# A change to a kernel

A Trainium2 kernel in raw Bass. Each change is traced through the code before it is run; then its result is given, and at the end why.

## The inputs

From the reference program:

~~~python
kernel_name = 'mk_dlrm_tower_d1_rec_r8_28bdd8'
~~~

The reference program's inputs, by name, type and shape:

~~~text
r_dense_t: float32 [512, 256]
ids: int32 [512, 26]
tbl_0: float32 [1250, 64]
tbl_1: float32 [12500, 64]
tbl_2: float32 [12500, 64]
tbl_3: float32 [1250, 64]
tbl_4: float32 [12500, 64]
tbl_5: float32 [1250, 64]
tbl_6: float32 [1250, 64]
tbl_7: float32 [1000, 64]
tbl_8: float32 [1250, 64]
tbl_9: float32 [1250, 64]
tbl_10: float32 [1000, 64]
tbl_11: float32 [1250, 64]
tbl_12: float32 [1250, 64]
tbl_13: float32 [1000, 64]
tbl_14: float32 [1000, 64]
tbl_15: float32 [125000, 64]
tbl_16: float32 [125000, 64]
tbl_17: float32 [1000, 64]
tbl_18: float32 [12500, 64]
tbl_19: float32 [1250, 64]
tbl_20: float32 [1250, 64]
tbl_21: float32 [1000, 64]
tbl_22: float32 [125000, 64]
tbl_23: float32 [12500, 64]
tbl_24: float32 [12500, 64]
tbl_25: float32 [1000, 64]
W_top1: float32 [768, 512]
b_top1: float32 [512]
W_top2: float32 [512, 256]
b_top2: float32 [256]
W_top3: float32 [256, 1]
L0_rec_Wd: float32 [128, 256]
L0_rec_gd: float32 [128]
L0_rec_bd: float32 [128]
L0_rec_Ws: float32 [128, 64]
L0_rec_gs: float32 [128]
L0_rec_bs: float32 [128]
L0_rec_Wsi: float32 [32, 26]
L0_rec_gsi: float32 [32]
L0_rec_bsi: float32 [32]
L0_rec_Wl: float32 [512, 528]
L0_rec_gl: float32 [512]
L0_rec_bl: float32 [512]
~~~

## The kernel

This version passes the check below. Parts that the changes do not touch are left out, as marked.

~~~python
from contextlib import ExitStack
import numpy as np
import concourse.bass as bass
from concourse import mybir
ALU = mybir.AluOpType
ACT = mybir.ActivationFunctionType
AX_X = mybir.AxisListType.X
F32 = mybir.dt.float32
BF16 = mybir.dt.bfloat16
I32 = mybir.dt.int32
P = 128
EPS = 1e-5
B = 512
NF = 26
D = 64
E = 128
PR = 32
DENSE = 256
OUT = 512
KEPT = 384
H1 = 512
H2 = 256
GROUP = 128
NG = B // GROUP
TILES = GROUP * NF // P
PAIRS = TILES // 2
HALF = TILES // 2
QS = 16
QUARTERS = GROUP // QS
BLOCKS = QUARTERS // 2
QUAD = 4 * D
ITEMS = 2 * PR + 3
SLOTS = QS // 4
NB = GROUP // 4
KC = PR // 8
ROW_ONE, ROW_S, ROW_XS = 32, 64, 96
ROWS_X = ROW_XS + 1
# ... lines 38 to 50 left out
LAST_PAIR = [(QS * NF * (c + 1) - 1) // P for c in range(BLOCKS)]
FIRST_PAIR = [QS * NF * c // P for c in range(BLOCKS)]
STEPS = NG * PAIRS
# ... lines 54 to 59 stand in the diff
    return [k] if rest == 0 and 0 <= k < n else []
def quads_at(tick, lag):
    return [k // 2 for k in pairs_at(tick, lag) if k % 2 == 0]
def blocks_at(tick, lag):
    return [BLOCKS * (k // PAIRS) + c for k in pairs_at(tick, lag) for c in range(BLOCKS) if LAST_PAIR[c] == k % PAIRS]
def groups_at(tick, lag, n=NG):
    return [g for g in range(n) if TICKS * PAIRS * (g + 1) + lag == tick]
def gram_entry(p, k):
    i, c = p % PR, KC * (p // PR) + k
    return None if i == c else (i, c) if i > c else (PR - 1 - i, PR - 1 - c)
STACKING = 16 * 4 * 4
# ... lines 71 to 77 stand in the diff
        eng.wait_ge(semaphore, value)
def dlrm_tower(nc, t):
    ctx = ExitStack()
    with ctx:
        def sb(name, shape, dt=F32):
            return ctx.enter_context(nc.sbuf_tensor(name, shape, dt))
        def pb(name, shape):
            return ctx.enter_context(nc.psum_tensor(name, shape, F32))
        def sem(name):
            return ctx.enter_context(nc.semaphore(name))
# ... lines 88 to 102 left out
        T = sb("T", [P, GROUP // 2, ITEMS])
        gram = sb("gram", [P, 2, ITEMS, NB])
        z = [sb(f"z{i}", [P, 2, 4, KC, NB]) for i in range(2)]
        zm = [sb(f"zm{i}", [P, KC, 4, NB]) for i in range(2)]
        zx = [sb(f"zx{i}", [P, 4, NB]) for i in range(2)]
        f_bn = sb("f_bn", [P, 6])
        f_mv = sb("f_mv", [P, 2])
        f_sd = sb("f_sd", [P, 1])
# ... lines 111 to 117 stand in the diff
        wbd = sb("wbd", [P, NSPAN, PR])
        proj_w = sb("proj_w", [P, P + E])
        ident = proj_w[:, 0:P]
# ... lines 121 to 141 left out
        denseT = sb("denseT", [P, DENSE // P, B])
# ... lines 143 to 149 left out
        wl = sb("wl", [P, KC, OUT])
        wlx = sb("wlx", [PR, OUT])
        wl5 = sb("wl5", [P, OUT])
        gb = sb("gb", [P, 4, KC])
        gg = sb("gg", [P, 4, KC])
        sel = sb("sel", [P, 2, KC, PR])
        fold = sb("fold", [P, KC, ROWS_X])
        fold_b = sb("fold_b", [P, KC, PR])
        foldx = sb("foldx", [PR, ROWS_X])
        gbsi = sb("gbsi", [PR, 2])
# ... lines 160 to 166 stand in the diff
        ones = sb("ones", [P, P])
        eps = sb("eps", [P, 1])
        warm = sb("warm", [P, 1])
        TU = [pb(f"tu{i}", [P, 512]) for i in range(NTU)]
        PC = [pb(f"pc{i}", [P, QS, PR]) for i in range(NPC)]
        PY = [pb(f"py{i}", [P, QS, PR]) for i in range(2)]
        PZ = pb("pz", [P, 512])
        PZv = PZ[:, 0:SLOTS * ITEMS].rearrange("p (b c) -> p c b", c=ITEMS)
        PF = pb("pf", [P, 512])
# ... lines 176 to 180 left out
        l_late = sem("l_late")
# ... lines 182 to 193 left out
        m1_done = sem("m1_done")
        m2_done = sem("m2_done")
        m3_done = sem("m3_done")
# ... lines 197 to 211 left out
        gram_ready = sem("gram_ready")
        f_sd_ready = sem("f_sd_ready")
        zT_ready = sem("zT_ready")
        h1_ready = sem("h1_ready")
        h2_ready = sem("h2_ready")
        y_ready = sem("y_ready")
# ... lines 218 to 221 left out
        zx_xs_ready = sem("zx_xs_ready")
        wl5_ready = sem("wl5_ready")
        d1_ready = sem("d1_ready")
# ... lines 225 to 243 left out
        f_bn_ready = sem("f_bn_ready")
        f_mv_ready = sem("f_mv_ready")
        f_r_ready = sem("f_r_ready")
# ... lines 247 to 259 stand in the diff
            row, k, column = of.ap
            return bass.AP(of.tensor, of.offset, [row, (NB * (PR - KC - 2 * KC * r), 2), k, column])
        def layer1(g, m):
            return PF[:, P * m:P * m + P] if g < NG - 1 else [*TU, *(c[:, :, :].rearrange("p b c -> p (b c)") for c in PC)][m][:, 0:P]
        def layer2(g, m):
            return PF[:, P * m:P * m + P] if g < NG - 1 else [PF, PZ][m][:, 0:P]
        def layer3(g):
            return PF[0:1, 0:GROUP] if g < NG - 1 else TU[0][0:1, 0:GROUP]
        block = ctx.enter_context(nc.Block())
        @block.sync
        def _(sp):
            sp.dma_start(index_parts[:, :], t["index_parts"]).then_inc(l_ids, 16)
            sp.dma_start(proj_w[:, :], t["proj_w"]).then_inc(l_proj, 16)
            sp.wait_ge(l_ids, 16)
            sp.dma_start(bias9[:, 0:E], t["bs"].partition_broadcast(P)).then_inc(l_nine, 16)
# ... lines 275 to 281 stand in the diff
                wait_if_any(sp, f_done, g - 1)
                for a in range(4):
                    for r in range(4):
                        sp.dma_start(z[g % 2][PR * r:PR * r + PR, :, a, :, samples], folded(g, a, r, samples)).then_inc(stacked[g % 2], 16)
            for g in range(NG - 1):
                stack(g, slice(0, NB))
            sp.wait_ge(y_ready, NG)
            sp.dma_start(t["out"].rearrange("b one -> one b"), y_row[:, :]).then_inc(stored, 16)
            sp.wait_ge(stored, 16)
        @block.gpsimd
        def _(pool):
            pool.memset(eps[:, :], EPS).then_inc(consts_ready, 1)
            pool.memset(ones[:, :], 1.0).then_inc(consts_ready, 1)
            pool.memset(mbd[:, :], 0.0).then_inc(consts_ready, 1)
            pool.memset(T[:, :, ITEMS - 1:ITEMS], 1.0).then_inc(consts_ready, 1)
            pool.memset(fold[:, :, :], 0.0).then_inc(consts_ready, 1)
            pool.memset(foldx[:, :], 0.0).then_inc(consts_ready, 1)
            for i in range(2):
                pool.memset(zx[i][:, :, :], 0.0).then_inc(consts_ready, 1)
            pool.wait_ge(consts_ready, 8)
            for i in range(2):
                pool.memset(zx[i][ROW_ONE:ROW_ONE + 1, :, :], 1.0).then_inc(consts_ready, 1)
            pool.wait_ge(consts_ready, 10)
            def gather(pairs):
                for pair in pairs:
# ... lines 307 to 309 left out
                    for half in range(2):
                        pool.indirect_dma_start(
                            emb[:, 2 * pair + half, :], None, t["tables"],
                            bass.IndirectOffsetOnAxis(ap=rows_at[:, 2 * g + half, j:j + 1], axis=0),
                        ).then_inc(gathered[pair], 16)
# ... lines 315 to 329 stand in the diff
                for half in range(2):
                    pe.wait_ge(gathered[2 * i + half], 32)
                    if half == 0:
                        wait_if_any(pe, multiplied, i + 1 - NTU)
                    if half == 0 and i == 0:
                        pe.wait_ge(l_proj, 16)
                    if half == 0 and i == 1:
                        pe.wait_ge(mbd_ready, 1)
                    mm = pe.transpose(TU[i % NTU][:, P * half:P * half + P],
                                      emb[:, 4 * i + 2 * half:4 * i + 2 * half + 2, :].rearrange("p t d -> p (t d)"), ident)
                mm.then_inc(t_done, 1)
            def spread_products(i):
# ... lines 342 to 344 left out
                for half in range(2):
                    mm = pe.matmul(TU[i % NTU][:, QUAD + P * half:QUAD + P * half + P],
                                   embT[:, i % 2, P * half:P * half + P], mbd[:, :], start=True, stop=True)
                mm.then_inc(v_done, 1)
            def combine(step):
# ... lines 350 to 353 left out
                of = emb[:, 2 * (g * PAIRS + j):2 * (g * PAIRS + j) + 2, :].rearrange("p t d -> p (t d)")
                for c, col, n, at in pieces(j):
# ... lines 356 to 359 left out
                    mm = pe.matmul(PC[m % NPC][:, :, :].rearrange("p b c -> p (b c)")[:, col:col + n], of,
                                   wbd[:, :, :].rearrange("p b c -> p (b c)")[:, at:at + n],
                                   start=first, stop=col + n == QS * PR, skip_group_check=True)
                    if j == LAST_PAIR[c]:
                        mm.then_inc(c_done, 1)
            def project(m):
# ... lines 366 to 375 left out
                for half in range(2):
                    at = slice(D * half, D * half + D)
                    mm = pe.matmul(PY[half][:, :, :].rearrange("p b c -> p (b c)"), wg[at, :],
                                   cs[at, m % 2, :, :].rearrange("p b c -> p (b c)"),
                                   start=False, stop=True, skip_group_check=True)
                mm.then_inc(y_done, 1)
            def gram_products(m, half):
                pe.wait_ge(T_ready, 2 * m + half + 1)
                if m % BLOCKS == 0 and half == 0:
                    pe.wait_ge(xcol_ready, m // BLOCKS + 1)
                wait_if_any(pe, gram_ready, 2 * m + half)
                at = QS // 2 * (2 * (m % BLOCKS) + half)
                for b in range(SLOTS):
                    for h in range(2):
                        of = T[:, at + 2 * b + h, :]
                        mm = pe.matmul(PZ[2 * PR * h:2 * PR * h + 2 * PR, ITEMS * b:ITEMS * (b + 1)],
                                       of[:, 0:2 * PR], of, start=True, stop=True)
                mm.then_inc(z_done, 1)
            def flat_layer(g, k):
# ... lines 395 to 442 stand in the diff
                    for m in range(H2 // P):
                        for c in range(H1 // P):
# ... lines 445 to 456 stand in the diff
                for c in range(H2 // P):
                    mm = pe.matmul(layer3(g), w3[:, c:c + 1], h2[:, c, :],
                                   start=(c == 0), stop=(c == H2 // P - 1))
                mm.then_inc(m3_done, 1)
            def bias_sums():
                pe.wait_ge(consts_ready, 2)
                pe.wait_ge(wsi_ready, 1)
                pe.matmul(PZ[:, 0:PR], ones[0:NF, :], wsi_rows[0:NF, 0, :], start=True, stop=True).then_inc(sc_done, 1)
            def spread_matrix():
                pe.wait_ge(l_proj, 16)
                pe.wait_ge(wsT_ready, 1)
                pe.transpose(TU[1][:, 0:P], wsT, ident).then_inc(wc_done, 1)
                pe.wait_ge(wc_ready, 1)
                pe.matmul(TU[1][:, P:2 * P], wc[:, :], wc[:, :], start=True, stop=True).then_inc(m_done, 1)
            def x_projected():
                pe.wait_ge(wd_ready, 1)
                pe.wait_ge(l_dense, 32)
                for g in range(NG):
                    for c in range(DENSE // P):
                        mm = pe.matmul(PF[:, E * g:E * g + E], denseT[:, c, GROUP * g:GROUP * (g + 1)], wdT[:, c, :],
                                       start=(c == 0), stop=(c == DENSE // P - 1))
                mm.then_inc(x_done, 1)
            def x_transposes():
                pe.wait_ge(x_rows_ready, 1)
                for g in range(NG):
                    mm = pe.transpose(PF[:, GROUP * g:GROUP * (g + 1)], x_rows[:, g, :], ident)
                mm.then_inc(xt_done, 1)
            def x_sums():
                pe.wait_ge(xT_ready, 1)
# ... lines 486 to 491 stand in the diff
                pe.matmul(PF[0:ROWS_X, :], foldx[:, :], wlx[:, :], start=False, stop=True).then_inc(w5_done, 1)
            for tick in range(START, END):
                for g in groups_at(tick, 41, NG - 2):
                    flat_layer(g, 1)
# ... lines 496 to 525 left out
                for m in blocks_at(tick, 12):
                    gram_products(m, 0)
                for g in groups_at(tick, 45, NG - 2):
# ... lines 529 to 536 stand in the diff
                    flat_layer(g, 0)
                for i in quads_at(tick, -20):
                    transposes(i)
# ... lines 540 to 588 left out
            flat_layer(last - 1, 1)
            flat_layer(last - 1, 2)
            combine(STEPS - 2)
            combine(STEPS - 1)
            flat_layer(last - 1, 3)
            flat_layer(last - 1, 4)
            project(end)
# ... lines 596 to 623 stand in the diff
        def _(act):
            act.wait_ge(consts_ready, 2)
            act.activation(warm[:, :], eps[:, :], ACT.Sqrt)
            act.dma_start(comb_w[:, :], t["comb_w"]).then_inc(l_comb, 16)
            act.dma_start(wdT[:, :, :], t["wdT"]).then_inc(l_dense, 16)
            act.dma_start(denseT[:, :, :], t["denseT"]).then_inc(l_dense, 16)
            def spread_matrix():
                act.wait_ge(wc_done, 1)
                act.activation(wc[:, :], TU[1][:, 0:P], ACT.Copy, scale=float(E) ** -0.5).then_inc(wc_ready, 1)
# ... lines 633 to 635 left out
                act.activation(mbd[D:P, D:P], TU[1][D:P, P + D:2 * P], ACT.Copy).then_inc(mbd_ready, 1)
            def embT_copy(i):
                act.wait_ge(t_done, i + 1)
                act.activation(embT[:, i % 2, :], TU[i % NTU][:, 0:QUAD], ACT.Copy).then_inc(embT_ready, 1)
            def u_spread(i):
                act.wait_ge(u_ms_ready, i + 1)
                act.activation(u_sd[:, i % 2, :], u_ms[:, i % 2, :], ACT.Sqrt).then_inc(u_sd_ready, 1)
            def c_copy(m):
                act.wait_ge(c_done, m + 1)
                wait_if_any(act, y_done, m - 1)
                act.activation(cs[:, m % 2, :, :], PC[m % NPC][:, :, :], ACT.Copy).then_inc(cs_ready, 1)
            def y_square(m):
                act.wait_ge(y_done, m + 1)
                for half in range(2):
                    act.activation(ysq[:, half, :, :], PY[half][:, :, :], ACT.Square,
                                   scale=float(PR) ** -0.5).then_inc(ysq_ready, 1)
            def y_spread(m):
                act.wait_ge(y_ms_ready, 2 * m + 2)
                act.activation(y_sd[:, m % 2, :, :], y_ms[:, m % 2, :, :], ACT.Sqrt, bias=eps[:, :]).then_inc(y_sd_ready, 1)
            def gram_copy(m, half):
                g, q = m // BLOCKS, 2 * (m % BLOCKS) + half
                act.wait_ge(z_done, 2 * m + half + 1)
                wait_if_any(act, stacked[g % 2], STACKING * (g // 2))
                act.activation(gram[:, g % 2, :, SLOTS * q:SLOTS * (q + 1)], PZv,
                               ACT.Copy).then_inc(gram_ready, 1)
            def x_columns(g):
                wait_if_any(act, z_done, g * QUARTERS)
                act.activation(T[:, :, 2 * PR:2 * PR + 2].rearrange("p (b h) s -> p b h s", h=2),
                               xT[:, GROUP * g:GROUP * (g + 1)].rearrange("p (h s b) -> p b h s", h=2, s=2), ACT.Copy).then_inc(xcol_ready, 1)
            def x_sums_copy(g):
# ... lines 666 to 668 left out
                act.activation(zx[g % 2][ROW_XS:ROW_XS + 1, :, :].rearrange("p a b -> p (a b)"),
                               xs[ROW_XS:ROW_XS + 1, g, :, :].rearrange("p a b -> p (a b)"),
                               ACT.Copy).then_inc(zx_xs_ready, 1)
            def f_spread(g):
# ... lines 673 to 688 stand in the diff
                    act.activation(h1[:, :, :], h1[:, :, :], ACT.Relu).then_inc(h1_ready, 1)
# ... lines 690 to 696 stand in the diff
                act.activation(wl[:, k, :], wl[:, k, :], ACT.Copy, scale=gg[:, 0, k:k + 1]).then_inc(wl_ready, 1)
# ... lines 698 to 704 stand in the diff
                act.activation(y_row[0:1, GROUP * g:GROUP * (g + 1)], layer3(g),
                               ACT.Copy).then_inc(y_ready, 1)
            def xs_copy():
                act.wait_ge(xs_done, 1)
                act.activation(xs[ROW_XS:ROW_XS + 1, :, :, :].rearrange("p g a b -> p (g a b)"), PF[0:1, :],
                               ACT.Copy).then_inc(xs_ready, 1)
            def wl5_copy():
                act.wait_ge(w5_done, 1)
                act.activation(wl5[0:ROWS_X, :], PF[0:ROWS_X, :], ACT.Copy).then_inc(wl5_ready, 1)
            def late_stack(g, samples):
                act.wait_ge(gram_ready, QUARTERS * (g + 1))
                for a, r in ACT_PARTS:
                    i = act.activation(z[g % 2][PR * r:PR * r + PR, :, a, :, samples], folded(g, a, r, samples), ACT.Copy)
                i.then_inc(late_stacked, 1)
            def x_spread():
# ... lines 720 to 725 left out
                act.activation(x_sd[:, :], x_ms[:, :], ACT.Sqrt, bias=eps[:, :]).then_inc(x_sd_ready, 1)
            def x_scaled():
                act.wait_ge(l_comb, 16)
                act.wait_ge(xt_done, 1)
# ... lines 730 to 743 stand in the diff
                    gram_copy(m, 1)
                for g in groups_at(tick, 75, NG - 2):
                    h1_relu(g)
# ... lines 747 to 811 left out
            f_spread(last - 1)
            y_square(end)
            gram_copy(end - 1, 0)
            y_spread(end)
            gram_copy(end - 1, 1)
# ... lines 817 to 831 stand in the diff
            def chain(ins):
                steps[0] += 1
                ins.then_inc(dve_setup, 1)
                dve.wait_ge(dve_setup, steps[0])
            def bias_parts():
# ... lines 837 to 848 left out
                dve.tensor_copy(bias_r[:, :, :], acc9[:, E:].unsqueeze(1).to_broadcast([P, QS, PR])).then_inc(bias_ready, 1)
            def place(k):
# ... lines 851 to 853 left out
                dve.tensor_tensor(wbd[:, AT[k]:AT[k] + n, :], wsi_rows[:, k, :].unsqueeze(1).to_broadcast([P, n, PR]),
                                  in_span[:, AT[k]:AT[k] + n].unsqueeze(2).to_broadcast([P, n, PR]),
                                  ALU.mult).then_inc(wbd_ready, 1)
            def x_normalised():
                dve.wait_ge(x_sd_ready, 1)
                dve.reciprocal(x_r[:, :], x_sd[:, :]).then_inc(x_r_ready, 1)
                dve.wait_ge(x_r_ready, 1)
# ... lines 861 to 867 stand in the diff
                chain(dve.tensor_tensor(gg[:, 1, :], ga, bB, ALU.mult))
                chain(dve.tensor_tensor(gg[:, 2, :], gB, ba, ALU.mult))
                chain(dve.tensor_tensor(gg[:, 3, :], ba, bB, ALU.mult))
                chain(dve.tensor_tensor(fold_b[:, :, :], sel[:, 1, :, :],
                                        gg[:, 2, :].unsqueeze(2).to_broadcast([P, KC, PR]), ALU.mult))
                to = fold[:, :, ROW_S:ROW_S + PR]
                chain(dve.tensor_tensor(to, sel[:, 0, :, :], gg[:, 1, :].unsqueeze(2).to_broadcast([P, KC, PR]), ALU.mult))
# ... lines 875 to 879 left out
            def first_layer_sums(g):
                dve.wait_ge(m1_done, g + 1)
                dve.wait_ge(d1_ready, H1 // P)
                wait_if_any(dve, m2_done, g)
                dve.tensor_tensor(h1[:, :, :], PF[:, :].rearrange("p (m b) -> p m b", b=GROUP),
                                  dense1[:, :, GROUP * g:GROUP * (g + 1)], ALU.add).then_inc(h1_sum_ready, 1)
            def centre_ws():
# ... lines 887 to 889 left out
                dve.tensor_tensor(wsT, wsT, ws_m[:, :].to_broadcast([P, E]), ALU.add).then_inc(wsT_ready, 1)
            def centre_wsi():
# ... lines 892 to 894 left out
                dve.tensor_tensor(wsi_rows, wsi_rows, wsi_m[:, :].unsqueeze(2).to_broadcast([P, HALF, PR]),
                                  ALU.add).then_inc(wsi_ready, 1)
            def centre_wd():
# ... lines 898 to 900 left out
                dve.tensor_tensor(wdT[:, :, :], wdT[:, :, :], wd_m[:, :].unsqueeze(2).to_broadcast([P, DENSE // P, E]),
                                  ALU.add).then_inc(wd_ready, 1)
            def gamma_weights():
                dve.wait_ge(wsT_ready, 1)
                dve.wait_ge(l_comb, 16)
                dve.tensor_tensor(wg[:, :], wsT, gs_b, ALU.mult).then_inc(wg_ready, 1)
            def u_sums(i):
                dve.wait_ge(v_done, i + 1)
                dve.tensor_tensor(prod[:, i % 2, :], TU[i % NTU][:, QUAD:2 * QUAD],
                                  emb[:, 4 * i:4 * i + 4, :].rearrange("p t d -> p (t d)"), ALU.mult).then_inc(multiplied, 1)
                dve.wait_ge(multiplied, i + 1)
                dve.tensor_reduce(u_sum[:, i % 2, :], prod[:, i % 2, :].rearrange("p (t d) -> p t d", d=D), AX_X,
                                  ALU.add).then_inc(u_sum_ready, 1)
                dve.wait_ge(u_sum_ready, i + 1)
                dve.tensor_scalar(u_ms[:, i % 2, :], u_sum[:, i % 2, :], 0.0, EPS, ALU.max, ALU.add).then_inc(u_ms_ready, 1)
            def scale_rows(i):
                dve.wait_ge(u_sd_ready, i + 1)
                dve.reciprocal(u_r[:, i % 2, :], u_sd[:, i % 2, :]).then_inc(u_r_ready, 1)
                dve.wait_ge(u_r_ready, i + 1)
                rows = emb[:, 4 * i:4 * i + 4, :]
                dve.tensor_tensor(rows, rows, u_r[:, i % 2, :].unsqueeze(2).to_broadcast([P, 4, D]),
                                  ALU.mult).then_inc(scaled, 1)
            def y_sums(m):
                for half in range(2):
                    dve.wait_ge(ysq_ready, 2 * m + half + 1)
                    dve.tensor_reduce(y_ms[:, m % 2, half, :], ysq[:, half, :, :], AX_X, ALU.add).then_inc(y_ms_ready, 1)
            def normalise(m):
                dve.wait_ge(y_sd_ready, m + 1)
                dve.reciprocal(y_r[:, m % 2, :, :], y_sd[:, m % 2, :, :]).then_inc(y_r_ready, 1)
                dve.wait_ge(y_r_ready, m + 1)
                at = QS * (m % BLOCKS)
                for half in range(2):
                    to = T[:, at + QS // 2 * half:at + QS // 2 * (half + 1), 0:2 * PR].rearrange("p b (s c) -> p b s c", s=2)
# ... lines 934 to 949 stand in the diff
                    i = dve.tensor_copy(z[g % 2][PR * r:PR * r + PR, :, a, :, samples], folded(g, a, r, samples))
# ... lines 951 to 964 stand in the diff
                    dve.wait_ge(gram_ready, (g + 1) * QUARTERS)
                    wait_if_any(dve, f_done, g - 1)
                of = gram[PR * a:PR * a + PR, g % 2, :, :]
                dve.tensor_copy(zx[g % 2][0:PR, a, :], of[:, 2 * PR + a % 2, :])
                i = dve.tensor_copy(zx[g % 2][ROW_S:ROW_S + PR, a, :], of[:, ITEMS - 1, :])
                if a == 3:
                    i.then_inc(linear_ready, 1)
            dve.wait_ge(l_ids, 16)
            dve.tensor_tensor(rows_at[:, :, :], ids.rearrange("p (h k) -> p h k", k=HALF),
                              bases.unsqueeze(1).to_broadcast([P, NG * TILES // HALF, HALF]),
                              ALU.add).then_inc(rows_ready, 1)
            for tick in range(START, END):
# ... lines 977 to 990 left out
                for g in groups_at(tick, 6, NG - 1):
                    linear_features(g, 0)
                for g in groups_at(tick, 44, NG - 2):
                    z_stats(g)
                if tick == -18:
                    centre_wd()
                for g in groups_at(tick, 32, NG - 1):
# ... lines 998 to 1003 stand in the diff
                    z_normalised(g)
                for g in groups_at(tick, 9, NG - 1):
                    linear_features(g, 2)
                if tick == -19:
                    centre_wsi()
                for g in groups_at(tick, 10, NG - 1):
                    linear_features(g, 3)
# ... lines 1011 to 1040 left out
            linear_features(last - 1, 3)
            normalise(end - 1)
            z_stats(last - 1)
# ... lines 1044 to 1058 stand in the diff
    tables = [a[f"tbl_{f}"] for f in range(NF)]
    base = np.cumsum([0] + [x.shape[0] for x in tables[:-1]]).astype(np.int32)
    row = np.arange(HALF * P)
    out = {"tables": np.concatenate(tables, axis=0)}
    half, c, b, s = np.meshgrid(np.arange(2), np.arange(BLOCKS), np.arange(SLOTS), np.arange(4), indexing="ij")
    order = (NB * s + SLOTS * (2 * c + half) + b).reshape(-1)
# ... lines 1065 to 1083 left out
    wl = np.zeros((P, KC, OUT), f32)
    gb = np.zeros((P, 4, KC), f32)
    sel = np.zeros((P, 2, KC, PR), f32)
    mask = np.zeros((P, KC), np.int32)
# ... lines 1088 to 1095 left out
    out |= {"wl": wl, "gb": gb, "sel": sel, "mask": mask}
    out["wlx"] = np.stack([wl_in[:, (i + 1) * i // 2] for i in range(PR)], axis=0)
    out["gbsi"] = np.stack([gsi, bsi], axis=1)
    glbl = np.stack([a["L0_rec_gl"][:KEPT], a["L0_rec_bl"][:KEPT]])
    out["glbl"] = np.ascontiguousarray(glbl.reshape(2, KEPT // P, P).transpose(2, 0, 1))
    w1 = np.concatenate([a["W_top1"][:KEPT], a["W_top1"][OUT:]], axis=0)
# ... lines 1102 to 1107 stand in the diff
def kernel(**inputs):
    import concourse.bacc as bacc
    from concourse.bass_utils import run_bass_kernel_spmd
# ... lines 1111 to 1118 left out
~~~

## The check

Each version is built for the chip and then run in the instruction-level simulator with its race detector on. The run must end, and the outputs must be finite and agree with the reference within bounds. A version can fail by a data race, a semaphore race, a deadlock, NaN or inf, wrong values, a read of memory that it has not written, or a refusal by the build. The simulator fills memory that was never written with NaN and refuses most reads of bytes that still belong to an earlier tile.

## Change 1, to the kernel above

~~~diff
--- before.py
+++ after.py
@@ -54,6 +54,7 @@
 QUADS = STEPS // 2
 QUADS_AHEAD = 3
 TICKS = 4
+CHUNKS = [3, 0, 1, 2]
 START, END = -24, 150
 def pairs_at(tick, lag, n=STEPS):
     k, rest = divmod(tick - lag, TICKS)
@@ -71,7 +72,9 @@
 ACT_PARTS = [(1, 1), (1, 2), (1, 3), (3, 2), (3, 3)]
 POOL_PARTS = [(2, 0), (2, 1), (2, 2), (2, 3)]
 DVE_PARTS = [(a, r) for a in range(4) for r in range(4) if (a, r) not in ACT_PARTS + POOL_PARTS]
-EARLY = NB // 2
+EARLY = [slice(0, NB // 2), slice(NB // 2, NB - NB // 4)]
+LATE = slice(NB - NB // 4, NB)
+LATE_LOADS = 13
 NTU, NPC = 2, 2
 def wait_if_any(eng, semaphore, value):
     if value > 0:
@@ -111,7 +114,12 @@
         f_r = sb("f_r", [P, 1])
         znorm = sb("znorm", [P, KEPT])
         zT = sb("zT", [P, KEPT // P, GROUP])
-        dense1 = sb("dense1", [P, H1 // P, (NG - 1) * GROUP])
+        dense1 = sb("dense1", [P, H1 // P, B])
+        f_raw = sb("f_raw", [P, OUT // P, GROUP])
+        f_sq = sb("f_sq", [P, OUT // P, GROUP])
+        sd = sb("sd", [P, GROUP])
+        dense_sd = sb("dense_sd", [P, H1 // P, GROUP])
+        r_row = sb("r_row", [1, GROUP])
         h1 = sb("h1", [P, H1 // P, GROUP])
         h2 = sb("h2", [P, H2 // P, GROUP])
         y_row = sb("y_row", [1, B])
@@ -160,7 +168,11 @@
         mask = sb("mask", [P, KC], I32)
         glbl = sb("glbl", [P, 2, KEPT // P])
         w1 = sb("w1", [P, (KEPT + DENSE) // P, H1])
+        wl_m = sb("wl_m", [P, KC])
+        wlx_m = sb("wlx_m", [PR, 1])
         b1 = sb("b1", [P, H1 // P])
+        b1_bl = sb("b1_bl", [P, H1 // P])
+        b2_row = sb("b2_row", [1, H2])
         w2 = sb("w2", [P, H1 // P, H2])
         b2 = sb("b2", [P, H2 // P])
         w3 = sb("w3", [P, H2 // P])
@@ -247,13 +259,27 @@
         znorm_ready = sem("znorm_ready")
         h1_sum_ready = sem("h1_sum_ready")
         stacked = [sem(f"stacked{i}") for i in range(2)]
+        early_stacked = sem("early_stacked")
         late_stacked = sem("late_stacked")
+        zx_late_ready = sem("zx_late_ready")
+        wl_centred = sem("wl_centred")
+        bl_done = sem("bl_done")
+        b1_ready = sem("b1_ready")
+        flat_done = sem("flat_done")
+        f_sq_ready = sem("f_sq_ready")
+        var_done = sem("var_done")
+        sd_ready = sem("sd_ready")
+        dense_sd_ready = sem("dense_sd_ready")
+        f_raw_ready = sem("f_raw_ready")
+        w1_ready = sem("w1_ready")
+        r_row_ready = sem("r_row_ready")
         linear_ready = sem("linear_ready")
         turned = sem("turned")
         merged = sem("merged")
         stored = sem("stored")
-        def f_bank(g):
-            return PF if g < NG - 1 else PY[0][:, :, :].rearrange("p b c -> p (b c)")
+        def last_flat(o):
+            return PY[CHUNKS.index(o) % 2][:, :, :].rearrange("p b c -> p (b c)")[:, 0:P]
+        variance = PY[0][:, :, :].rearrange("p b c -> p (b c)")[:, 2 * P:3 * P]
         def folded(g, a, r, columns):
             at = PR * (a % 2) + KC * r
             of = gram[PR * a:PR * a + PR, g % 2, at:at + KC, columns]
@@ -275,7 +301,7 @@
             sp.dma_start(sel9[:, :, :], t["sel9"]).then_inc(l_nine, 16)
             sp.wait_ge(gathered[5], 32)
             for dst, src in ((wl, "wl"), (wlx, "wlx"), (gb, "gb"), (sel, "sel"), (gbsi, "gbsi"), (mask, "mask"),
-                             (glbl, "glbl"), (w1, "w1"), (b1, "b1"), (w2, "w2"), (b2, "b2"), (w3, "w3")):
+                             (glbl, "glbl"), (w1, "w1"), (b1, "b1"), (w2, "w2"), (b2, "b2"), (b2_row, "b2_row"), (w3, "w3")):
                 sp.dma_start(dst[tuple(slice(None) for _ in dst.shape)], t[src]).then_inc(l_late, 16)
             def stack(g, samples):
                 sp.wait_ge(gram_ready, g * QUARTERS + samples.stop // SLOTS)
@@ -315,15 +341,22 @@
             pool.wait_ge(rows_ready, 1)
             gather(range(STEPS))
             last = NG - 1
-            pool.wait_ge(gram_ready, NG * QUARTERS - QUARTERS // 2)
             pool.wait_ge(f_done, last - 1)
-            for a in range(4):
-                for r in range(4):
-                    pool.tensor_copy(z[last % 2][PR * r:PR * r + PR, :, a, :, 0:EARLY], folded(last, a, r, slice(0, EARLY)))
+            for samples in EARLY:
+                pool.wait_ge(gram_ready, last * QUARTERS + samples.stop // SLOTS)
+                for a in range(4):
+                    for r in range(4):
+                        i = pool.tensor_copy(z[last % 2][PR * r:PR * r + PR, :, a, :, samples], folded(last, a, r, samples))
+                i.then_inc(early_stacked, 1)
             pool.wait_ge(gram_ready, NG * QUARTERS)
             for a, r in POOL_PARTS:
-                i = pool.tensor_copy(z[last % 2][PR * r:PR * r + PR, :, a, :, EARLY:], folded(last, a, r, slice(EARLY, NB)))
+                i = pool.tensor_copy(z[last % 2][PR * r:PR * r + PR, :, a, :, LATE], folded(last, a, r, LATE))
             i.then_inc(late_stacked, 1)
+            for a in (2, 3):
+                of = gram[PR * a:PR * a + PR, last % 2, :, :]
+                pool.tensor_copy(zx[last % 2][0:PR, a, :], of[:, 2 * PR + a % 2, :])
+                i = pool.tensor_copy(zx[last % 2][ROW_S:ROW_S + PR, a, :], of[:, ITEMS - 1, :])
+            i.then_inc(zx_late_ready, 1)
         @block.tensor
         def _(pe):
             def transposes(i):
@@ -395,48 +428,79 @@
                 if k == 0:
                     pe.wait_ge(merged, g + 1)
                     pe.wait_ge(zx_xs_ready, g + 1)
-                    if g < NG - 1:
-                        wait_if_any(pe, y_ready, g)
+                    wait_if_any(pe, y_ready, g)
                     if g == 0:
                         pe.wait_ge(d1_ready, H1 // P)
                         pe.wait_ge(wl5_ready, 1)
                         pe.wait_ge(wl_ready, KC)
                 if k < KC:
-                    pe.matmul(f_bank(g)[:, :], zm[g % 2][:, k, :, :].rearrange("p a b -> p (a b)"), wl[:, k, :],
+                    pe.matmul(PF[:, :], zm[g % 2][:, k, :, :].rearrange("p a b -> p (a b)"), wl[:, k, :],
                               start=(k == 0), stop=False)
                 else:
                     pe.wait_ge(linear_ready, g + 1)
-                    pe.matmul(f_bank(g)[:, :], zx[g % 2][0:ROWS_X, :, :].rearrange("p a b -> p (a b)"), wl5[0:ROWS_X, :],
+                    pe.matmul(PF[:, :], zx[g % 2][0:ROWS_X, :, :].rearrange("p a b -> p (a b)"), wl5[0:ROWS_X, :],
                               start=False, stop=True).then_inc(f_done, 1)
             def z_transposes(g):
                 pe.wait_ge(znorm_ready, g + 1)
                 for c in range(KEPT // P):
-                    mm = pe.transpose(f_bank(g)[:, P * c:P * c + P], znorm[:, P * c:P * c + P], ident)
+                    mm = pe.transpose(PF[:, P * c:P * c + P], znorm[:, P * c:P * c + P], ident)
                 mm.then_inc(tz_done, 1)
+            def last_flat_layer(n):
+                o = CHUNKS[n]
+                if n == 0:
+                    pe.wait_ge(merged, NG + 1)
+                wait_if_any(pe, f_raw_ready, n - 1)
+                for k in range(KC):
+                    pe.matmul(last_flat(o), wl[:, k, P * o:P * o + P], zm[(NG - 1) % 2][:, k, :, :].rearrange("p a b -> p (a b)"),
+                              start=(k == 0), stop=False)
+                if n == 0:
+                    pe.wait_ge(zx_xs_ready, NG)
+                    pe.wait_ge(zx_late_ready, 2)
+                pe.matmul(last_flat(o), wl5[0:ROWS_X, P * o:P * o + P], zx[(NG - 1) % 2][0:ROWS_X, :, :].rearrange("p a b -> p (a b)"),
+                          start=False, stop=True).then_inc(flat_done, 1)
+            def square_sums(n):
+                o = CHUNKS[n]
+                pe.wait_ge(f_sq_ready, n + 1)
+                pe.wait_ge(f_raw_ready, OUT // P - 1)
+                mm = pe.matmul(variance, ones[:, :], f_sq[:, o, :], start=(n == 0), stop=(n == OUT // P - 1), skip_group_check=True)
+                if n == OUT // P - 1:
+                    mm.then_inc(var_done, 1)
+            def bias_rows():
+                pe.wait_ge(l_late, 16 * LATE_LOADS)
+                pe.wait_ge(wl5_ready, 1)
+                for m in range(H1 // P):
+                    for c in range(KEPT // P):
+                        mm = pe.matmul(PF[:, m:m + 1], w1[:, c, P * m:P * m + P], glbl[:, 1, c:c + 1],
+                                       start=(c == 0), stop=(c == KEPT // P - 1))
+                mm.then_inc(bl_done, 1)
             def dense_layer(m):
                 if m == 0:
-                    pe.wait_ge(l_late, 16 * 12)
-                    pe.wait_ge(wl5_ready, 1)
+                    pe.wait_ge(b1_ready, 1)
                 wait_if_any(pe, d1_ready, m)
                 for c in range(DENSE // P):
-                    mm = pe.matmul(PF[:, 0:(NG - 1) * GROUP], w1[:, 3 + c, P * m:P * m + P], denseT[:, c, 0:(NG - 1) * GROUP],
+                    mm = pe.matmul(PF[:, :], w1[:, 3 + c, P * m:P * m + P], denseT[:, c, :],
                                    start=(c == 0), stop=(c == DENSE // P - 1))
                 mm.then_inc(d1_done, 1)
             def mlp1(g, m):
                 pe.wait_ge(zT_ready, g + 1)
+                if g == 0 and m == 0:
+                    pe.wait_ge(w1_ready, KEPT // P)
                 for c in range(3):
                     mm = pe.matmul(layer1(g, m), w1[:, c, P * m:P * m + P], zT[:, c, :], start=(c == 0), stop=(c == 2))
                 if m == H1 // P - 1:
                     mm.then_inc(m1_done, 1)
-            def mlp1_dense(g, m):
-                for c in (3, 4):
-                    pe.matmul(layer1(g, m), w1[:, c, P * m:P * m + P], denseT[:, c - 3, GROUP * g:GROUP * (g + 1)],
-                              start=(c == 3), stop=False)
-            def mlp1_rest(g, m):
-                pe.wait_ge(zT_ready, g + 1)
-                for c in range(3):
-                    mm = pe.matmul(layer1(g, m), w1[:, c, P * m:P * m + P], zT[:, c, :], start=False, stop=(c == 2))
-                mm.then_inc(m1_done, 1)
+            def last_mlp1(c):
+                pe.wait_ge(f_raw_ready, CHUNKS.index(c) + 1)
+                for m in range(H1 // P):
+                    pe.matmul(layer1(NG - 1, m), w1[:, c, P * m:P * m + P], f_raw[:, c, :], start=(c == 0), stop=False)
+            def last_dense(m):
+                pe.wait_ge(dense_sd_ready, m // 2 + 1)
+                pe.matmul(layer1(NG - 1, m), ident, dense_sd[:, m, :], start=False, stop=True).then_inc(m1_done, 1)
+            def last_bias2():
+                pe.wait_ge(sd_ready, 1)
+                pe.wait_ge(y_ready, NG - 1)
+                for m in range(H2 // P):
+                    pe.matmul(layer2(NG - 1, m), b2_row[0:1, P * m:P * m + P], sd[0:1, :], start=True, stop=False)
             def mlp2(g):
                 if g < NG - 1:
                     pe.wait_ge(h1_ready, g + 1)
@@ -445,12 +509,11 @@
                             mm = pe.matmul(layer2(g, m), w2[:, c, P * m:P * m + P], h1[:, c, :],
                                            start=(c == 0), stop=(c == H1 // P - 1))
                 else:
-                    pe.wait_ge(y_ready, g)
                     for c in range(H1 // P):
                         pe.wait_ge(h1_ready, g + c + 1)
                         for m in range(H2 // P):
                             mm = pe.matmul(layer2(g, m), w2[:, c, P * m:P * m + P], h1[:, c, :],
-                                           start=(c == 0), stop=(c == H1 // P - 1))
+                                           start=False, stop=(c == H1 // P - 1))
                 mm.then_inc(m2_done, 1)
             def mlp3(g):
                 pe.wait_ge(h2_ready, g + 1)
@@ -486,6 +549,7 @@
                 pe.matmul(PF[0:1, :], ones[:, 0:1], xT[:, :], start=True, stop=True).then_inc(xs_done, 1)
             def folded_weights():
                 pe.wait_ge(fold_ready, 1)
+                pe.wait_ge(wl_centred, 2)
                 pe.wait_ge(xs_ready, 1)
                 for k in range(KC):
                     pe.matmul(PF[0:ROWS_X, :], fold[:, k, :], wl[:, k, :], start=(k == 0), stop=False)
@@ -529,8 +593,10 @@
                     flat_layer(g, 2)
                 for g in groups_at(tick, 63, NG - 2):
                     mlp1(g, 0)
-                if tick == 20:
+                if tick == 26:
                     folded_weights()
+                if tick == 35:
+                    bias_rows()
                 for g in groups_at(tick, 69, NG - 2):
                     mlp1(g, 3)
                 for g in groups_at(tick, 40, NG - 2):
@@ -596,28 +662,30 @@
             gram_products(end - 1, 0)
             z_transposes(last - 1)
             gram_products(end - 1, 1)
-            mlp1_dense(last, 1)
             gram_products(end, 0)
+            mlp1(last - 1, 0)
             gram_products(end, 1)
-            mlp1(last - 1, 0)
-            mlp1_dense(last, 2)
             mlp1(last - 1, 1)
-            mlp1_dense(last, 3)
             mlp1(last - 1, 2)
             mlp1(last - 1, 3)
-            flat_layer(last, 0)
-            flat_layer(last, 1)
-            flat_layer(last, 2)
-            flat_layer(last, 3)
-            flat_layer(last, 4)
+            last_flat_layer(0)
+            last_flat_layer(1)
+            last_flat_layer(2)
+            last_flat_layer(3)
+            square_sums(0)
+            square_sums(1)
+            square_sums(2)
+            last_mlp1(0)
+            square_sums(3)
             mlp2(last - 1)
-            z_transposes(last)
+            last_mlp1(1)
             mlp3(last - 1)
-            mlp1_dense(last, 0)
-            mlp1_rest(last, 0)
-            mlp1_rest(last, 1)
-            mlp1_rest(last, 2)
-            mlp1_rest(last, 3)
+            last_mlp1(2)
+            last_dense(0)
+            last_dense(1)
+            last_dense(2)
+            last_dense(3)
+            last_bias2()
             mlp2(last)
             mlp3(last)
         @block.scalar
@@ -673,16 +741,31 @@
                 act.wait_ge(f_mv_ready, g + 1)
                 act.activation(f_sd[:, :], f_mv[:, 1:2], ACT.Sqrt, bias=eps[:, :]).then_inc(f_sd_ready, 1)
             def z_scaled(g):
-                act.wait_ge(l_late, 16 * 12)
+                act.wait_ge(l_late, 16 * LATE_LOADS)
                 act.wait_ge(tz_done, g + 1)
                 for c in range(KEPT // P):
-                    a = act.activation(zT[:, c, :], f_bank(g)[:, P * c:P * c + P], ACT.Identity, scale=glbl[:, 0, c:c + 1], bias=glbl[:, 1, c:c + 1])
+                    a = act.activation(zT[:, c, :], PF[:, P * c:P * c + P], ACT.Copy)
                 a.then_inc(zT_ready, 1)
+            def scale_w1(c):
+                act.wait_ge(bl_done, 1)
+                act.activation(w1[:, c, :], w1[:, c, :], ACT.Copy, scale=glbl[:, 0, c:c + 1]).then_inc(w1_ready, 1)
+            def last_squares(n):
+                act.wait_ge(f_raw_ready, n + 1)
+                act.activation(f_sq[:, CHUNKS[n], :], f_raw[:, CHUNKS[n], :], ACT.Square, scale=float(OUT) ** -0.5).then_inc(f_sq_ready, 1)
+            def last_sd():
+                act.wait_ge(var_done, 1)
+                act.activation(sd[:, :], variance, ACT.Sqrt, bias=eps[:, :]).then_inc(sd_ready, 1)
+            def late_linear(g):
+                for a in range(2):
+                    of = gram[PR * a:PR * a + PR, g % 2, :, :]
+                    act.activation(zx[g % 2][0:PR, a, :], of[:, 2 * PR + a % 2, :], ACT.Copy)
+                    i = act.activation(zx[g % 2][ROW_S:ROW_S + PR, a, :], of[:, ITEMS - 1, :], ACT.Copy)
+                i.then_inc(zx_late_ready, 1)
             def dense_copy(m):
                 if m == 0:
-                    act.wait_ge(l_late, 16 * 12)
+                    act.wait_ge(b1_ready, 1)
                 act.wait_ge(d1_done, m + 1)
-                act.activation(dense1[:, m, :], PF[:, 0:(NG - 1) * GROUP], ACT.Identity, bias=b1[:, m:m + 1]).then_inc(d1_ready, 1)
+                act.activation(dense1[:, m, :], PF[:, :], ACT.Identity, bias=b1_bl[:, m:m + 1]).then_inc(d1_ready, 1)
             def h1_relu(g):
                 if g < NG - 1:
                     act.wait_ge(h1_sum_ready, g + 1)
@@ -690,7 +773,7 @@
                 else:
                     for m in range(H1 // P):
                         act.wait_ge(m1_done, g + m + 1)
-                        act.activation(h1[:, m, :], layer1(g, m), ACT.Relu, bias=b1[:, m:m + 1]).then_inc(h1_ready, 1)
+                        act.activation(h1[:, m, :], layer1(g, m), ACT.Relu).then_inc(h1_ready, 1)
             def scale_wl(k):
                 act.wait_ge(w5_done, 1)
                 act.wait_ge(fold_ready, 1)
@@ -698,7 +781,10 @@
             def h2_relu(g):
                 act.wait_ge(m2_done, g + 1)
                 for m in range(H2 // P):
-                    a = act.activation(h2[:, m, :], layer2(g, m), ACT.Relu, bias=b2[:, m:m + 1])
+                    if g < NG - 1:
+                        a = act.activation(h2[:, m, :], layer2(g, m), ACT.Relu, bias=b2[:, m:m + 1])
+                    else:
+                        a = act.activation(h2[:, m, :], layer2(g, m), ACT.Relu)
                 a.then_inc(h2_ready, 1)
             def y_copy(g):
                 act.wait_ge(m3_done, g + 1)
@@ -730,14 +816,17 @@
                 act.activation(xT[:, :], PF[:, :], ACT.Identity, scale=gdbd[:, 0:1],
                                bias=gdbd[:, 1:2]).then_inc(xT_ready, 1)
             for tick in range(START, END):
-                for k in pairs_at(tick, 28, KC):
+                for k in pairs_at(tick, 32, KC):
                     scale_wl(k)
                 for g in groups_at(tick, -38, NG - 1):
                     x_sums_copy(g)
                 if tick == 1:
                     x_scaled()
-                if tick == 23:
+                if tick == 30:
                     wl5_copy()
+                if tick == 41:
+                    for c in range(KEPT // P):
+                        scale_w1(c)
                 for m in pairs_at(tick, 44, H1 // P):
                     dense_copy(m)
                 for m in blocks_at(tick, 17):
@@ -817,15 +906,18 @@
             z_scaled(last - 1)
             gram_copy(end, 0)
             gram_copy(end, 1)
-            late_stack(last, slice(EARLY, NB))
+            late_stack(last, LATE)
+            late_linear(last)
             h1_relu(last - 1)
-            f_spread(last)
+            last_squares(0)
+            last_squares(1)
+            last_squares(2)
+            last_squares(3)
+            last_sd()
             h2_relu(last - 1)
-            z_scaled(last)
             y_copy(last - 1)
             h1_relu(last)
             h2_relu(last)
-            y_copy(last)
         @block.vector
         def _(dve):
             steps = [0]
@@ -861,7 +953,7 @@
                 dve.tensor_tensor(x_rows[:, :, :], PF[:, :].rearrange("p (g e) -> p g e", e=E),
                                   x_r[:, :].unsqueeze(2).to_broadcast([P, NG, E]), ALU.mult).then_inc(x_rows_ready, 1)
             def fold_weights():
-                dve.wait_ge(l_late, 16 * 12)
+                dve.wait_ge(l_late, 16 * LATE_LOADS)
                 dve.wait_ge(consts_ready, 10)
                 ga, gB, ba, bB = (gb[:, i, :] for i in range(4))
                 chain(dve.tensor_tensor(gg[:, 0, :], ga, gB, ALU.mult))
@@ -934,16 +1026,50 @@
                     dve.tensor_tensor(to, PY[half][:, :, :].rearrange("p (b s) c -> p b s c", s=2),
                                       y_r[:, m % 2, half, :].rearrange("p (b s) -> p b s", s=2).unsqueeze(3)
                                       .to_broadcast([P, QS // 2, 2, PR]), ALU.mult).then_inc(T_ready, 1)
+            def turn_and_choose(g, samples, n):
+                dve.stream_shuffle(zm[g % 2][:, ::-1, :, samples].rearrange("p k a b -> p a k b"), z[g % 2][:, 1, :, :, samples],
+                                   [PR - 1 - i for i in range(PR)]).then_inc(turned, 1)
+                dve.wait_ge(turned, n)
+                dve.copy_predicated(zm[g % 2][:, :, :, samples],
+                                    mask[:, :].unsqueeze(2).unsqueeze(3).to_broadcast([P, KC, 4, samples.stop - samples.start]),
+                                    z[g % 2][:, 0, :, :, samples].rearrange("p a k b -> p k a b")).then_inc(merged, 1)
             def merge(g):
-                if g < NG - 1:
-                    dve.wait_ge(stacked[g % 2], STACKING * (g // 2 + 1))
-                else:
-                    dve.wait_ge(late_stacked, 3)
-                dve.stream_shuffle(zm[g % 2][:, ::-1, :, :].rearrange("p k a b -> p a k b"), z[g % 2][:, 1, :, :, :],
-                                   [PR - 1 - i for i in range(PR)]).then_inc(turned, 1)
-                dve.wait_ge(turned, g + 1)
-                dve.copy_predicated(zm[g % 2][:, :, :, :], mask[:, :].unsqueeze(2).unsqueeze(3).to_broadcast([P, KC, 4, NB]),
-                                    z[g % 2][:, 0, :, :, :].rearrange("p a k b -> p k a b")).then_inc(merged, 1)
+                dve.wait_ge(stacked[g % 2], STACKING * (g // 2 + 1))
+                turn_and_choose(g, slice(0, NB), g + 1)
+            def early_merge():
+                dve.wait_ge(early_stacked, 2)
+                turn_and_choose(NG - 1, slice(0, LATE.start), NG)
+            def late_merge():
+                dve.wait_ge(late_stacked, 3)
+                turn_and_choose(NG - 1, LATE, NG + 1)
+            def centre_wl():
+                dve.wait_ge(l_late, 16 * LATE_LOADS)
+                chain(dve.tensor_reduce(wl_m[:, :], wl[:, :, :], AX_X, ALU.add))
+                chain(dve.tensor_scalar(wl_m[:, :], wl_m[:, :], -1.0 / OUT, None, ALU.mult))
+                dve.tensor_tensor(wl[:, :, :], wl[:, :, :], wl_m[:, :].unsqueeze(2).to_broadcast([P, KC, OUT]),
+                                  ALU.add).then_inc(wl_centred, 1)
+            def centre_wlx():
+                chain(dve.tensor_reduce(wlx_m[:, :], wlx[:, :], AX_X, ALU.add))
+                chain(dve.tensor_scalar(wlx_m[:, :], wlx_m[:, :], -1.0 / OUT, None, ALU.mult))
+                dve.tensor_tensor(wlx[:, :], wlx[:, :], wlx_m[:, :].to_broadcast([PR, OUT]), ALU.add).then_inc(wl_centred, 1)
+            def bias_of_bl():
+                dve.wait_ge(bl_done, 1)
+                dve.tensor_tensor(b1_bl[:, :], PF[:, 0:H1 // P], b1[:, :], ALU.add).then_inc(b1_ready, 1)
+            def last_chunk(n):
+                dve.wait_ge(flat_done, n + 1)
+                dve.tensor_copy(f_raw[:, CHUNKS[n], :], last_flat(CHUNKS[n])).then_inc(f_raw_ready, 1)
+            def scaled_dense(half):
+                if half == 0:
+                    dve.wait_ge(sd_ready, 1)
+                ms = slice(2 * half, 2 * half + 2)
+                dve.tensor_tensor(dense_sd[:, ms, :], dense1[:, ms, GROUP * (NG - 1):],
+                                  sd[:, :].unsqueeze(1).to_broadcast([P, 2, GROUP]), ALU.mult).then_inc(dense_sd_ready, 1)
+            def last_reciprocal():
+                dve.reciprocal(r_row[:, :], sd[0:1, :]).then_inc(r_row_ready, 1)
+            def last_y():
+                dve.wait_ge(m3_done, NG)
+                dve.wait_ge(r_row_ready, 1)
+                dve.tensor_tensor(y_row[0:1, GROUP * (NG - 1):], layer3(NG - 1), r_row[:, :], ALU.mult).then_inc(y_ready, 1)
             def late_stack(g, samples):
                 dve.wait_ge(gram_ready, QUARTERS * (g + 1))
                 for a, r in DVE_PARTS:
@@ -951,14 +1077,14 @@
                 i.then_inc(late_stacked, 1)
             def z_stats(g):
                 dve.wait_ge(f_done, g + 1)
-                dve.bn_stats(f_bn[:, :], f_bank(g)[:, :]).then_inc(f_bn_ready, 1)
+                dve.bn_stats(f_bn[:, :], PF[:, :]).then_inc(f_bn_ready, 1)
                 dve.wait_ge(f_bn_ready, g + 1)
                 dve.bn_aggr(f_mv[:, :], f_bn[:, :]).then_inc(f_mv_ready, 1)
             def z_normalised(g):
                 dve.wait_ge(f_sd_ready, g + 1)
                 dve.reciprocal(f_r[:, :], f_sd[:, :]).then_inc(f_r_ready, 1)
                 dve.wait_ge(f_r_ready, g + 1)
-                dve.tensor_scalar(znorm[:, :], f_bank(g)[:, 0:KEPT], f_mv[:, 0:1], f_r[:, :],
+                dve.tensor_scalar(znorm[:, :], PF[:, 0:KEPT], f_mv[:, 0:1], f_r[:, :],
                                   ALU.subtract, ALU.mult).then_inc(znorm_ready, 1)
             def linear_features(g, a):
                 if a == 0:
@@ -998,6 +1124,12 @@
                     merge(g)
                 if tick == 6:
                     fold_weights()
+                if tick == 10:
+                    centre_wl()
+                if tick == 18:
+                    centre_wlx()
+                if tick == 38:
+                    bias_of_bl()
                 for g in groups_at(tick, 7, NG - 1):
                     linear_features(g, 1)
                 for g in groups_at(tick, 44, NG - 2):
@@ -1044,15 +1176,18 @@
             z_normalised(last - 1)
             y_sums(end)
             normalise(end)
-            late_stack(last, slice(EARLY, NB))
-            merge(last)
-            linear_features(last, 0)
+            early_merge()
+            late_stack(last, LATE)
+            late_merge()
             first_layer_sums(2)
-            linear_features(last, 1)
-            linear_features(last, 2)
-            linear_features(last, 3)
-            z_stats(last)
-            z_normalised(last)
+            last_chunk(0)
+            last_chunk(1)
+            last_chunk(2)
+            last_chunk(3)
+            scaled_dense(0)
+            scaled_dense(1)
+            last_reciprocal()
+            last_y()
 def layouts(inputs):
     f32 = np.float32
     a = {k: np.asarray(v) for k, v in inputs.items()}
@@ -1102,6 +1237,7 @@
     out["w1"] = np.ascontiguousarray(w1.reshape(-1, P, H1).transpose(1, 0, 2))
     out["b1"] = np.ascontiguousarray(a["b_top1"].reshape(-1, P).T)
     out["w2"] = np.ascontiguousarray(a["W_top2"].reshape(-1, P, H2).transpose(1, 0, 2))
+    out["b2_row"] = a["b_top2"].reshape(1, H2)
     out["b2"] = np.ascontiguousarray(a["b_top2"].reshape(-1, P).T)
     out["w3"] = np.ascontiguousarray(a["W_top3"].reshape(-1, P).T)
     return out
~~~

### Trace

1. Hunks in order.
- CHUNKS = [3,0,1,2]. EARLY becomes slices 0:16 and 16:24, LATE is 24:32, LATE_LOADS is 13.
- New SBUF: f_raw, f_sq, sd, dense_sd, r_row, wl_m, wlx_m, b1_bl, b2_row. dense1 grows to B columns. New semaphores follow.
- f_bank goes; `last_flat` (PY[0]/PY[1], columns 0:128) and `variance` (PY[0], columns 256:384) come.
- SP loads b2_row. Pool stacks in two early parts, then LATE, then zx for a=2,3.
- PE: chunked last flat layer, square sums, bias_rows, full-width dense_layer, last MLP scaled by sd. folded_weights moves to tick 26, bias_rows is at 35.
- ACT: plain zT copy, scale_w1, squares, sd, late_linear; shifted ticks. DVE: centring, split merge, last_chunk, scaled_dense, last_y. The host adds b2_row.

2. Load count. The list is wl, wlx, gb, sel, gbsi, mask, glbl, w1, b1, w2, b2, b2_row, w3: 13 loads, 208 increments. The printed waits use `16 * LATE_LOADS`, the full total, so no partial count is trusted. PE reads b2_row after its own wait in bias_rows.

3. Is the algebra sound? wl loses its row mean over OUT, and wlx too. `pe.wait_ge(wl_centred, 2)` precedes the folding, so wl5 is a combination of centred rows. scale_wl multiplies per partition, which keeps a zero mean. So f has mean zero and its variance is the sum of f²/512. Square with scale 512^-0.5 gives f²/512, and ones as the stationary operand sums over partitions into every output row. For the last group h1 becomes sd times its true value: scaled w1 on raw f, plus sd·dense1. layer2 gets sd·b2, and y is multiplied by 1/sd. With sd > 0, relu commutes with that factor. dense1 holds b1 plus W1ᵀ·bl, used by all groups now that zT is a plain copy. The algebra agrees.

4. bias_rows and w1. Could scale_w1 overwrite w1 while bias_rows reads it? bias_rows puts `inc(bl_done, 1)` on its last matmul, and scale_w1 waits for it. mlp1(0,0) waits w1_ready 3. dense_layer reads chunks 3 and 4, which are not scaled. Columns of PF: each start clears bits only after the earlier column's group is finished, and data stays. DVE reads PF[:,0:4] after bl_done; dense_layer(0) waits b1_ready.

5. Setup order. DVE tick 6 fold, 10 and 18 centring; PE 26 folds; ACT 30 copies wl5; PE 35 bias_rows; DVE 38; ACT 41 scales w1, and dense_copy starts at 44. scale_wl runs at 32, 36, 40, 44, after wl5_copy on ACT, its wait on w5_done satisfied by PE 26. Apart from dense_copy's wait on `d1_done`, every wait here points to an earlier tick. The dense_layer calls on PE are among lines left out; they must follow bias_rows there. ACT's consumer at 44 suggests it, but the printed lines do not show it. First flat layers are at tick 52+40 = 92, well after.

6. Early stacking. gram_ready for group 3 starts at 24; the waits are 24+4 and 24+6, then 32. Quarter q fills samples 4q to 4q+3, so 28 covers 0:16 and 30 covers 0:24. Could DVE block? early_merge waits early_stacked 2, which needs 30, that is blocks 0 to 14 of the PE/ACT stream (m=14 gives 29 and 30). normalise(15) is already issued before early_merge, so nothing waits back on DVE. Pool's f_done 2 covers reuse of z[1] and zm[1] from group 1.

7. Split merge. turned: groups 0 to 2 give 3, early 4, late 5; the waits are 4 and 5. merged: 4 and 5; PE waits NG+1 = 5, so both parts are written. Patterns: shuffle output (a, k reversed, b) had three free dims before the split; copy_predicated's sliced output is (k,a) stride 32 by b, and z is (k,a,b). The dimension count does not exceed the whole version's. late_stacked 3 counts ACT, Pool and DVE, all of its increments.

8. zx for the last group. ACT writes a=0,1 and Pool a=2,3; each increments zx_late_ready once, and PE waits 2. WAR against group 1's matmul: Pool has f_done 2; ACT has already passed tz_done 3 in z_scaled(2), which PE issues later than that matmul. gram is read after gram_ready 32. Pool increments on its last copy only: each Q7 core takes instructions in its own order and completion needs all eight cores, so this covers the earlier copies. zx_xs_ready 4 was already awaited by the former last flat layer; its fourth producer is left out.

9. PY banks. Chunks n=0,2 use PY[0], n=1,3 PY[1]. Before n=0, merged 5 comes after normalise(15), the last PY reader on DVE; y_square lies before that. n=2 waits f_raw_ready 1, n=3 waits 2, so each bank's reader has finished. Could square_sums collide with last_chunk on PY[0]? `pe.wait_ge(f_raw_ready, OUT // P - 1)` is 3, so chunk n=2 has been copied; chunk n=3 is in the other bank. The start clears PY[0]'s bits, but both flat groups there are complete. ACT reads variance after var_done.

10. Layer 1 banks for the last group: TU0, TU1, PC0, PC1, each with one open group. c=0 starts, c=1,2 accumulate, last_dense stops; PE order is c 0,1,2. Waits: c=0 f_raw 2, c=1 3, c=2 4, matching CHUNKS. The earlier readers of TU and PC precede the final project.

11. Tail cycle check. DVE: late_merge, first_layer_sums(2) with m1_done 3 (mlp1 of group 2 precedes last_flat_layer on PE), chunks, scaled_dense. ACT: h1_relu(2), squares, sd, h2_relu(2), y_copy(2), h1_relu(3). PE: square_sums, mlp2(2), last_mlp1(1), mlp3(2), last_mlp1(2), last_dense, last_bias2. mlp2(2) needs h1_ready 3, issued by ACT ahead of the squares. sd_ready needs square_sums(3), ahead of mlp2(2). No cycle appears.

12. last_bias2 writes PF and PZ columns 0:128 with start, after y_ready 3 (PF read by y_copy(2)); PZ's last gram copy precedes merged 5. mlp2(last) then adds with start=False on bits just set in separate banks. mlp3 reuses TU0 after h1_relu read it. y_ready reaches 4 only through last_y, itself behind PE's wait for 3, so neither wait can be met by the wrong increment. last_y has one PSUM input and r_row on partition 0, which is legal.

13. Space: the additions come to about 10 KiB per partition; much of the allocation is unprinted, so no total is formed.

14. Nothing found fails. The riskiest access is the variance start in PY[0], closed by the f_raw_ready wait of 3; the remaining doubt is the unseen dense_layer tick against tick 35. The forecast is a pass.

Verdict before the run: it passes the check (chance of passing: 84 in 100).

### Result

The version passed the check.

## Why change 1 passed

A near version failed with a data race:

~~~text
PsumBankConflict: PSUM bank conflict (core 0): Activation READ(py1) and the earlier PE WRITE(py1) both use PSUM bank 5, partitions 0-31, and nothing orders them: the earlier instruction is PE instruction #624 and engine Activation is only synchronized with PE instructions through #614.
Prior Instruction I-1483 :  PE Matmult out=[dt.float32@py1_set:[[512, 128], [1, 128]]] in=[dt.float32@zx1_set:[[128, 97], [1, 128]], dt.float32@wl5_set+128:[[512, 97], [1, 128]]] start_tensor_calc=False stop_tensor_calc=True tile_size=(128, 128) tile_position=(0, 0)  update:S[flat_done]++1
[cut]
~~~

From that version to this one (the hunks that bear on the fault; 8 others are left out):

~~~diff
--- before.py
+++ after.py
@@ -277,5 +279,5 @@
         stored = sem("stored")
         def last_flat(o):
-            return PY[o % 2][:, :, :].rearrange("p b c -> p (b c)")[:, P * (o // 2):P * (o // 2) + P]
+            return PY[CHUNKS.index(o) % 2][:, :, :].rearrange("p b c -> p (b c)")[:, 0:P]
         variance = PY[0][:, :, :].rearrange("p b c -> p (b c)")[:, 2 * P:3 * P]
         def folded(g, a, r, columns):
@@ -444,11 +446,13 @@
                     mm = pe.transpose(PF[:, P * c:P * c + P], znorm[:, P * c:P * c + P], ident)
                 mm.then_inc(tz_done, 1)
-            def last_flat_layer(o):
-                if o == OUT // P - 1:
+            def last_flat_layer(n):
+                o = CHUNKS[n]
+                if n == 0:
                     pe.wait_ge(merged, NG + 1)
+                wait_if_any(pe, f_raw_ready, n - 1)
                 for k in range(KC):
                     pe.matmul(last_flat(o), wl[:, k, P * o:P * o + P], zm[(NG - 1) % 2][:, k, :, :].rearrange("p a b -> p (a b)"),
                               start=(k == 0), stop=False)
-                if o == OUT // P - 1:
+                if n == 0:
                     pe.wait_ge(zx_xs_ready, NG)
                     pe.wait_ge(zx_late_ready, 2)
@@ -456,6 +460,7 @@
                           start=False, stop=True).then_inc(flat_done, 1)
             def square_sums(n):
-                o = SQUARES[n]
+                o = CHUNKS[n]
                 pe.wait_ge(f_sq_ready, n + 1)
+                pe.wait_ge(f_raw_ready, OUT // P - 1)
                 mm = pe.matmul(variance, ones[:, :], f_sq[:, o, :], start=(n == 0), stop=(n == OUT // P - 1), skip_group_check=True)
                 if n == OUT // P - 1:
@@ -738,9 +745,12 @@
                 act.wait_ge(tz_done, g + 1)
                 for c in range(KEPT // P):
-                    a = act.activation(zT[:, c, :], PF[:, P * c:P * c + P], ACT.Copy, scale=glbl[:, 0, c:c + 1])
+                    a = act.activation(zT[:, c, :], PF[:, P * c:P * c + P], ACT.Copy)
                 a.then_inc(zT_ready, 1)
+            def scale_w1(c):
+                act.wait_ge(bl_done, 1)
+                act.activation(w1[:, c, :], w1[:, c, :], ACT.Copy, scale=glbl[:, 0, c:c + 1]).then_inc(w1_ready, 1)
             def last_squares(n):
-                act.wait_ge(flat_done, n + 1)
-                act.activation(f_sq[:, SQUARES[n], :], last_flat(SQUARES[n]), ACT.Square, scale=float(OUT) ** -0.5).then_inc(f_sq_ready, 1)
+                act.wait_ge(f_raw_ready, n + 1)
+                act.activation(f_sq[:, CHUNKS[n], :], f_raw[:, CHUNKS[n], :], ACT.Square, scale=float(OUT) ** -0.5).then_inc(f_sq_ready, 1)
             def last_sd():
                 act.wait_ge(var_done, 1)
@@ -1043,7 +1056,7 @@
                 dve.wait_ge(bl_done, 1)
                 dve.tensor_tensor(b1_bl[:, :], PF[:, 0:H1 // P], b1[:, :], ALU.add).then_inc(b1_ready, 1)
-            def last_chunk(c):
-                dve.wait_ge(flat_done, SQUARES.index(c) + 1)
-                dve.tensor_scalar(zT[:, c, :], last_flat(c), glbl[:, 0, c:c + 1], None, ALU.mult).then_inc(zg_ready, 1)
+            def last_chunk(n):
+                dve.wait_ge(flat_done, n + 1)
+                dve.tensor_copy(f_raw[:, CHUNKS[n], :], last_flat(CHUNKS[n])).then_inc(f_raw_ready, 1)
             def scaled_dense(half):
                 if half == 0:
~~~

The easiest place to break is reuse of the two PY banks: four chunks of the last flat layer share them, so PE writes a bank that another engine has just been reading.

In the near version ACT squared a chunk straight from PSUM, `last_flat(SQUARES[n])`, behind `flat_done, n + 1`. PE ran chunk 3 first, since the waits stand there, and no chunk waited for a reader, and chunks 3 and 1 both lay in PY[1]. The message's write has `wl5_set+128`, which is chunk 1. It is PE #624, while ACT is synchronized through #614. At five matmuls a chunk, that gap is two chunks, the second of them chunk 1, so the read is likely `last_squares(0)` on chunk 3. Its columns differ from chunk 1's; the bank is the same. The message and the PSUM skill page give the rule: two engines on one bank and quadrant must be ordered, whichever columns they use.

Now only DVE reads the chunks, in `last_chunk`, and ACT squares `f_raw` in SBUF. `wait_if_any(pe, f_raw_ready, n - 1)` makes trip 2 wait for one copy, trip 0's, and trip 3 for two, the second being trip 1's, which empties each bank before its reuse. `pe.wait_ge(f_raw_ready, OUT // P - 1)` then keeps the variance sums off PY[0] until trip 2's chunk is copied.

The trace in hindsight. Step 9 decided it: trips 0 and 2 use PY[0], trips 1 and 3 PY[1], with waits of 1 and 2 before reuse and 3 before the variance. The near version failed where that first wait was missing. Step 14 ranked the variance start riskiest; the near run shows the chunk reuse breaking first, and step 9 had closed that too.



Step 5 rested on the left-out `dense_layer` calls, and step 8 on the unprinted fourth `zx_xs_ready` producer. Step 13 formed no space total; its additions recount to 10276 bytes per partition. The pass settles these doubts for the build and simulator; on the chip, not run.

To carry over. When a change makes several result chunks share PSUM banks, list for each bank every write and every engine that reads it, and check that the next write waits for the previous reader even where the columns differ.
